# A change to a kernel

A Trainium2 kernel in raw Bass. Each change is traced through the code before it is run; then its result is given, and at the end why.

## The inputs

The reference program's inputs, by name, type and shape:

~~~text
x: float32 [64, 64, 256]
cond_512: float32 [64, 128]
itok_BxS_0_999: int32 [64, 64]
itok_BxS_0_4: int32 [64, 64]
cond_64: float32 [64, 64]
fside_Bx32_0: float32 [64, 32]
mask_BxS_ik0: int32 [64, 64]
L0_cond_down_project: float32 [256, 64]
L0_cond_down_gamma: float32 [128, 64]
L0_cond_down_beta: float32 [128, 64]
L0_cond_up_project: float32 [64, 256]
L0_cond_up_gamma: float32 [128, 256]
L0_cond_up_beta: float32 [128, 256]
L1_cond_W_dec: float32 [128, 7710]
L1_cond_b_dec: float32 [7710]
L1_cond_V: float32 [30, 256]
L2_cond_k_aff_w: float32 [256, 128]
L2_cond_k_aff_b: float32 [256]
L2_cond_k_w: float32 [256, 256]
L2_cond_k_b: float32 [256]
L2_cond_o_aff_w: float32 [256, 128]
L2_cond_o_aff_b: float32 [256]
L2_cond_o_w: float32 [256, 256]
L2_cond_o_b: float32 [256]
L3_cond_pw_g: float32 [250, 256]
L3_cond_pw_b: float32 [250, 256]
L3_cond_cp_g: float32 [5, 256]
L3_cond_cp_b: float32 [5, 256]
L3_cond_tm_g: float32 [5, 256]
L3_cond_tm_b: float32 [5, 256]
L3_cond_ms_g: float32 [3, 256]
L3_cond_ms_b: float32 [3, 256]
L3_cond_mem_W1: float32 [128, 256]
L3_cond_mem_b1: float32 [256]
L3_cond_mem_W2: float32 [256, 256]
L3_cond_mem_b2: float32 [256]
L3_cond_mem_g: float32 [256]
L3_cond_mem_be: float32 [256]
L3_cond_noi_W1: float32 [64, 256]
L3_cond_noi_b1: float32 [256]
L3_cond_noi_W2: float32 [256, 256]
L3_cond_noi_b2: float32 [256]
L3_cond_noi_g: float32 [256]
L3_cond_noi_be: float32 [256]
L3_cond_res_W1: float32 [32, 256]
L3_cond_res_b1: float32 [256]
L3_cond_res_W2: float32 [256, 256]
L3_cond_res_b2: float32 [256]
L3_cond_res_g: float32 [256]
L3_cond_res_be: float32 [256]
L3_cond_int_W1: float32 [1536, 256]
L3_cond_int_b1: float32 [256]
L3_cond_int_W2: float32 [256, 256]
L3_cond_int_b2: float32 [256]
L3_cond_int_g: float32 [256]
L3_cond_int_be: float32 [256]
L3_cond_aw: float32 [6]
~~~

## The kernel

This version passes the check below. Parts that the changes do not touch are left out, as marked.

~~~python
from contextlib import ExitStack
import concourse.bass as bass
from concourse import mybir
F32 = mybir.dt.float32
BF16 = mybir.dt.bfloat16
I32 = mybir.dt.int32
ALU = mybir.AluOpType
ACT = mybir.ActivationFunctionType
AX = mybir.AxisListType
B, S, D = 64, 64, 256
CB = 8
N = CB * S
NC = B // CB
NT = N // 128
NH, HD = 16, 16
H0 = 64
K1 = 30
NP = 3
TERMS = ((0, 0), (0, 1), (1, 0), (1, 1), (0, 2), (2, 0))
LN_EPS = 1e-5
DEMOD_EPS = 1e-8
SCALE = HD ** -0.5
QG = 16
MLPS = ("mem", "noi", "res")
def build(nc, t, out):
    ctx = ExitStack()
    with ctx:
        def sb(name, shape, dt=F32):
            return ctx.enter_context(nc.sbuf_tensor(name, shape, dt))
        def sem(name):
            return ctx.enter_context(nc.semaphore(name))
        ident = sb("ident", [128, 128])
        batch_eye = sb("batch_eye", [128, B])
        rowclass = sb("rowclass", [128, 1])
        neghalf = sb("neghalf", [128, 128])
        ones3 = sb("ones3", [3, 128], BF16)
        w_down = sb("w_down", [128, 2, 128])
        w_up = sb("w_up", [H0, D + H0])
# ... lines 39 to 43 left out
        v1 = sb("v1", [K1, D])
        kwT = sb("kwT", [128, 2, D])
        owT = sb("owT", [128, 2, D])
        style = sb("style", [128, 2, 2, B])
        demod = sb("demod", [128, 2, 2, B])
        cols = sb("cols", [128, 14])
        w1 = sb("w1", [128, 12, D])
        w2 = sb("w2", [128, 2, D])
        tables = sb("tables", [24, 4 * D], BF16)
        b2_parts = sb("b2_parts", [3, D], BF16)
        last_gb = sb("last_gb", [128, 2, D])
        vec_rows = sb("vec_rows", [B, D])
        pw_idx = sb("pw_idx", [128, NC * NT], I32)
        pw_now = sb("pw_now", [128, NT], I32)
        bd = sb("bd", [128, 128, NP, S], BF16)
        bd_f32 = bd[:, :, :, :].rearrange("p a c b -> p (a c b)").bitcast(F32)
        w_dec = bd_f32[:, 0:K1 * (D + 1)].rearrange("p (k i) -> p k i", k=K1)
        xin = sb("xin", [128, NT, D])
        xT = sb("xT", [128, 2, N])
# ... lines 63 to 66 left out
        x0 = sb("x0", [128, 2, N])
        u_chunk = sb("u_chunk", [128, 2, CB, 32])
        u1 = sb("u1", [K1, N])
        ys = sb("ys", [128, 2, N])
        x1 = sb("x1", [128, 2, N])
        kx = sb("kx", [128, 2, N])
# ... lines 73 to 76 left out
        ex = sb("ex", [128, NH, S])
        ep = sb("ep", [128, NH, NP, S], BF16)
        rz = sb("rz", [128, 4, QG])
        av = sb("av", [128, HD, S])
        attnT = sb("attnT", [128, 2, N])
        tT = sb("tT", [128, 2, N])
        tmp_o, th = tT, tT
        x1r = sb("x1r", [128, 2, N])
        x2T = sb("x2T", [128, 2, N])
        x2k = sb("x2k", [128, NT, D])
        stats = sb("stats", [128, 3, NT, 6])
        mv = sb("mv", [128, 3, NT, 2])
        ve = sb("ve", [128, 3, NT])
        rstd = sb("rstd", [128, 3, NT])
        xn = sb("xn", [128, NT, D])
        h1 = sb("h1", [128, NT, D])
        pwgb = sb("pwgb", [128, NT, 2 * D])
        xnT = sb("xnT", [128, 2, N])
        hnT = sb("hnT", [128, 2, N])
        idx_rows = sb("idx_rows", [24, N], I32)
        onehot = sb("onehot", [24, N], BF16)
# ... lines 98 to 107 stand in the diff
        dgam = xnT[:, 0, 192:256]
        dbet = xnT[:, 0, 256:320]
        bdec = xnT[:, 1, 0:60].rearrange("p (a k) -> p a k", a=2)
        bdec_last = xnT[0:K1, 1, 64:65]
        aw = xnT[:, 1, 72:78]
        awx = xnT[:, 1, 80:96]
        tabT = xnT[:, 1, 96:122].rearrange("p (a r) -> p a r", a=2)
        style2 = xnT[:, 1, 128:384].rearrange("p (l a b) -> p l a b", l=2, a=2)
        ugam = hnT[:, 0, 0:D]
# ... lines 117 to 140 stand in the diff
        P01, P23 = pp[:, 0:1024], pp[:, 1024:2048]
        P2, P3 = pp[:, 1024:1536], pp[:, 1536:2048]
        kx_dram = nc.dram_tensor("kx_dram", [CB, HD, NH, NP * S], BF16, kind="Internal").ap()
        av_dram = nc.dram_tensor("av_dram", [CB, NH, HD, S], F32, kind="Internal").ap()
# ... lines 145 to 160 stand in the diff
        d_td = sem("keys_loaded"); d_bdk = sem("key_blocks_loaded"); d_v = sem("values_loaded")
        d_exw = sem("exp_stored"); d_bde = sem("exp_blocks_loaded"); d_ow = sem("av_stored"); d_or = sem("attnT_loaded")
        d_idx = sem("indices_loaded"); d_pw = [sem(f"pw_gathered{i}") for i in range(NT)]; d_out = sem("out_stored")
        p_xT = sem("p_xT"); p_down = sem("p_down"); p_db = sem("p_db"); p_up = sem("p_up"); p_ub = sem("p_ub")
# ... lines 165 to 183 left out
        def after(eng, s, c, n=1):
            if isinstance(c, int) and c < 0:
                return
            eng.wait_ge(s, (c + 1) * n)
# ... lines 188 to 195 left out
        def by_batch2(ap):
# ... lines 197 to 205 stand in the diff
            step(NC - 1, NC - 2, NC - 3)
# ... lines 207 to 248 stand in the diff
                    sp.dma_start(u_chunk[:, :, :, :].rearrange("p i b k -> p i (b k)"),
                                 u_dram[:, :, bass.ds(a * CB * 32, CB * 32)]).then_inc(d_u, 16)
# ... lines 251 to 288 left out
                if a is not None:
# ... lines 290 to 295 stand in the diff
                                     td[r, :, :, :].rearrange("p h c s -> p h (c s)")).then_inc(d_bdk, 16)
# ... lines 297 to 308 left out
                if a is not None:
# ... lines 310 to 316 stand in the diff
            sp.wait_ge(d_ow, 16 * NC)
            sp.wait_ge(d_exw, 16 * NC)
        @block.gpsimd
        def _(gp):
# ... lines 321 to 324 left out
            gp.memset(vt[:, HD:HD + 1, 0:1, :], 1.0).then_inc(s_const, 1)
            gp.memset(vt[:, HD:HD + 1, 1:NP, :], 0.0).then_inc(s_const, 1)
            gp.memset(src5[:, 2 * D:3 * D], 0.0).then_inc(s_const, 1)
            gp.memset(src3[:, 0:2 * D], 0.0).then_inc(s_const, 1)
# ... lines 329 to 344 stand in the diff
                gp.tensor_scalar(ve[:, i, :], mv[:, i, :, 1], LN_EPS, None, ALU.add).then_inc(g_ve[i], 1)
# ... lines 346 to 351 stand in the diff
                                     per_batch2(style[:, 1, :, :], d), ALU.mult).then_inc(g_ao, 1)
                    after(gp, d_idx, d, 32)
                    after(gp, p_hid, d - 1)
                    settled(gp)
                    gp.tensor_scalar(onehot[:, :], idx_rows[:, :], rowclass[0:24, :], None, ALU.is_equal
                                     ).then_inc(g_oh, 1)
                    gp.tensor_copy(by_batch(ind[:, :]), per_batch(batch_eye[0:B, :], B, d)).then_inc(g_ind, 1)
                    rsqrt(0, d)
                    after(gp, v_xn, d, NT)
                    gp.tensor_tensor(x2k[:, :, :], x2k[:, :, :],
# ... lines 362 to 367 stand in the diff
                    gp.tensor_copy(pw_now[:, :], pw_idx[:, bass.ds(b * NT, NT)]).then_inc(g_pw, 1)
# ... lines 369 to 374 left out
                if d is not None:
                    rsqrt(2, d)
                    after(gp, v_yg, d)
                    after(gp, g_x2b, d)
# ... lines 379 to 385 stand in the diff
            pe.wait_ge(s_load, LOADED)
            pe.wait_ge(s_const, 12)
# ... lines 388 to 391 left out
            for l in range(2):
                for a in range(2):
                    q = 256 + 64 * (2 * l + a)
                    mm(ph[:, q:q + 64], affT[:, l, 128 * a:128 * a + 128], condT, start=True, stop=True)
# ... lines 396 to 452 stand in the diff
                        ins = mm(dst[:, 512 * o:512 * o + 512], w[:, k, 128 * o:128 * o + 128], x[:, k, :],
                                 start=(k == 0), stop=(k == 1))
                ins.then_inc(s, 1)
# ... lines 456 to 479 left out
            def values(q, b):
# ... lines 481 to 486 left out
                for g in range(QG):
                    o = 512 * (q % 2) + (HD + 1) * g
                    for n, (p, r) in enumerate(TERMS):
                        ins = mm(pk[:, o:o + HD + 1], bd[:, :, p, QG * q + g], vt[:, :, r, QG * q + g],
                                 start=(n == 0), stop=(n == len(TERMS) - 1))
                ins.then_inc(p_av, 1)
            def step(a, b, d):
                if a is not None:
# ... lines 495 to 505 stand in the diff
                    after(pe, v_av, b - 1, 4)
# ... lines 507 to 513 left out
                if a is not None:
                    after(pe, a_act0, a)
                    for o in range(2):
# ... lines 517 to 522 stand in the diff
                    after(pe, v_row_mid, a)
                    after(pe, v_t2, a)
                    for o in range(2):
# ... lines 526 to 534 stand in the diff
                    after(pe, d_u, a, 16)
                    for q in range(CB):
                        for k in range(2):
                            ins = mm(P2[0:32, S * q:S * q + S], u_chunk[:, k, q, :], x0[:, k, S * q:S * q + S],
                                     start=(k == 0), stop=(k == 1))
                    ins.then_inc(p_u, 1)
                if d is not None:
# ... lines 542 to 544 left out
                    for j in range(NT):
                        for f in range(2):
# ... lines 547 to 552 stand in the diff
                        q = 3 * D + 128 * o
                        mm(ph[:, 512 * o:512 * o + 512], tables[:, q:q + 128], onehot[:, :], start=True, stop=False,
# ... lines 555 to 604 left out
                if d is not None:
                    after(pe, v_hid, d)
                    for j in range(NT):
                        o = ph[:, D * j:D * j + D]
                        for k in range(2):
# ... lines 610 to 631 stand in the diff
                    fn(xT[:, :, :], halves(P01), ACT.Copy).then_inc(a_xT, 1)
                    after(act, v_t2, a)
                    fn(act0, t1, ACT.Relu).then_inc(a_act0, 1)
# ... lines 635 to 658 left out
                if d is not None:
                    after(act, p_hnT, d)
                    after(act, p_hid, d - 1)
                    fn(hnT[:, :, :], halves(P23), ACT.Copy).then_inc(a_hnT, 1)
                    after(act, p_hid, d)
# ... lines 664 to 670 stand in the diff
            seq = [0]
            def ordered(ins):
                seq[0] += 1
# ... lines 674 to 687 stand in the diff
            cp(ug[:, :, :], ph[:, 128:256].rearrange("p (a b) -> p a b", a=2))
            for l in range(2):
                for a in range(2):
                    q = 256 + 64 * (2 * l + a)
                    ts(style[:, l, a, :], ph[:, q:q + 64], cols[:, 4 * l + a:4 * l + a + 1], None, ALU.add)
# ... lines 693 to 758 stand in the diff
                after(ve_, v_bn[i], c, NT)
                settled(ve_)
                for j in range(NT):
                    ve_.bn_aggr(mv[:, i, j, :], stats[:, i, j, :]).then_inc(v_mv[i], 1)
# ... lines 763 to 768 left out
            def quotients(q, b):
# ... lines 770 to 773 left out
                ve_.reciprocal(rz[:, q, :], pkq[:, HD, :]).then_inc(v_rz, 1)
                ve_.wait_ge(v_rz, 4 * b + q + 1)
                tt(av[:, :, QG * q:QG * q + QG], pkq[:, 0:HD, :],
# ... lines 777 to 782 stand in the diff
                       per_batch(batch_eye[64:128, :], 64, a), ALU.mult).then_inc(v_row_in, 1)
                    tt(by_batch(t1), by_batch(P2[0:H0, :]), per_batch(dg[:, :], H0, a), ALU.mult
                       ).then_inc(v_t1, 1)
# ... lines 786 to 791 stand in the diff
                    tt(by_batch2(x0[:, :, :]), by_batch2(halves(P01)), per_batch2(ug[:, :, :], a), ALU.mult
# ... lines 793 to 795 left out
                if b is not None:
# ... lines 797 to 799 left out
                    after(ve_, v_max, b)
# ... lines 801 to 806 stand in the diff
                if b is not None:
                    after(ve_, a_ep0, b)
                    tt(ex[:, :, :], ex[:, :, :], ep[:, :, 0, :], ALU.subtract).then_inc(v_er, 1)
                if d is not None:
                    after(ve_, p_o, d)
                    tt(by_batch2(tmp_o[:, :, :]), by_batch2(halves(ph[:, :])), per_batch2(demod[:, 1, :, :], d),
                       ALU.mult).then_inc(v_o, 1)
                    after(ve_, v_o, d)
                    after(ve_, d_x1r, d, 16)
# ... lines 816 to 818 left out
                if b is not None:
# ... lines 820 to 825 stand in the diff
# ... lines 826 to 835 left out
                if d is not None:
# ... lines 837 to 843 left out
                    tt(h1[:, :, :], h1[:, :, :], pwgb[:, :, D:2 * D], ALU.add).then_inc(v_h1, 1)
                    after(ve_, v_h1, d)
                    moments(1, h1, d)
# ... lines 847 to 852 stand in the diff
# ... lines 853 to 883 left out
                if d is not None:
# ... lines 885 to 888 left out
# ... lines 889 to 895 stand in the diff
# ... lines 896 to 902 left out
    w_dec = g["L1_cond_W_dec"].reshape(128, D + 1, K1)
    b_dec = g["L1_cond_b_dec"].reshape(D + 1, K1)
    rowclass = np.zeros((128, 1), f)
# ... lines 906 to 910 left out
        "batch_eye": np.tile(np.eye(B, dtype=f), (2, 1)),
# ... lines 912 to 940 left out
~~~

## The check

Each version is built for the chip and then run in the instruction-level simulator with its race detector on. The run must end, and the outputs must be finite and agree with the reference within bounds. A version can fail by a data race, a semaphore race, a deadlock, NaN or inf, wrong values, a read of memory that it has not written, or a refusal by the build. The simulator fills memory that was never written with NaN and refuses most reads of bytes that still belong to an earlier tile. The race detector takes semaphore waits and drains, with what follows from them, as order. Queue order serves between TensorE's matmuls and transposes, except in the row-tile case below; on another engine it does not order a compute instruction's write after an earlier compute instruction's read, whatever the distance. It also counts as data races, when nothing orders them, two engines on one PSUM bank and 32-partition quadrant, reads included; two matmuls from different row tiles of one tiling mode into one bank and quadrant; and two Pool instructions in which different Q7 cores both read or both write the same 16 partitions, the cores being counted from each operand's start partition. A wait on an engine's compute instruction covers its earlier compute instructions. Most reads of SBUF or PSUM bytes last written under another tensor's name are refused, padding included.

## Change 1, to the kernel above

~~~diff
--- before.py
+++ after.py
@@ -98,10 +98,10 @@
         ind = sb("ind", [B, N])
         hid = sb("hid", [128, 2, N])
         yn = h1
-        ex_flat = ex[:, :, :].rearrange("p a b -> p (a b)")
-        av_flat = av[:, :, :].rearrange("p a b -> p (a b)")
-        u_pieces = [xT, x0, x1, ys]
-        u_piece = [u[:, :, :].rearrange("p a n -> p (a n)").rearrange("p (b k) -> p b k", k=32) for u in u_pieces]
+        def flat(ap):
+            return ap.rearrange("p a b -> p (a b)")
+        u_pieces = [flat(u[:, :, :]) for u in (kx, av, ex, attnT)]
+        u_piece = [u.rearrange("p (b k) -> p b k", k=32) for u in u_pieces]
         condT = xnT[:, 0, 0:B]
         c64T = xnT[0:64, 0, 64:64 + B]
         fsT = xnT[0:32, 0, 128:128 + B]
@@ -117,24 +117,25 @@
         ubet = hnT[:, 0, D:2 * D]
         affT = hnT[:, 1, :].rearrange("p (l i) -> p l i", l=2)
         mw1 = {"mem": hid[:, 0, 0:D], "noi": hid[0:64, 0, D:2 * D], "res": hid[0:32, 1, 0:D]}
+        ep_f32 = ep[:, :, :, :].rearrange("p a b c -> p (a b c)").bitcast(F32)
         mw2 = {"mem": tmp_o[:, 0, :].rearrange("p (k j) -> p k j", k=2),
                "noi": tmp_o[:, 1, :].rearrange("p (k j) -> p k j", k=2),
-               "res": x2T[:, 0, :].rearrange("p (k j) -> p k j", k=2)}
+               "res": ep_f32[:, 0:2 * D].rearrange("p (k j) -> p k j", k=2)}
         sq = x1r[:, :, :].rearrange("p l (k o) -> p l k o", k=2)
-        rows = pwgb[0:B, :, :].rearrange("p a b -> p (a b)")[:, 0:6 * D].rearrange("p (r j) -> p r j", r=6)
-        rows2 = attnT[0:B, :, :].rearrange("p a b -> p (a b)").rearrange("p (r j) -> p r j", r=4)
-        mx = ex_flat[:, 0:384].rearrange("p (m a b) -> p m a b", m=3, a=2)
-        mth = ex_flat[:, 384:768].rearrange("p (m a b) -> p m a b", m=3, a=2)
+        rows = flat(pwgb[0:B, :, :])[:, 0:6 * D].rearrange("p (r j) -> p r j", r=6)
+        rows2 = h1[0:B, :, :]
+        mx = flat(ex[:, :, :])[:, 0:384].rearrange("p (m a b) -> p m a b", m=3, a=2)
+        mth = flat(ex[:, :, :])[:, 384:768].rearrange("p (m a b) -> p m a b", m=3, a=2)
         mvec = xn[0:B, 0:3, :]
-        mvT = av_flat[:, 0:384].rearrange("p (m a b) -> p m a b", m=3, a=2)
-        src5 = ep[0:5, :, :, :].rearrange("p a b c -> p (a b c)").bitcast(F32)[:, 0:4 * D]
-        src3 = x2k[0:3, :, :].rearrange("p a b -> p (a b)")
-        parts5 = h1[0:5, :, :].rearrange("p a b -> p (a b)").bitcast(BF16)[:, 0:2048].rearrange("p (s c) -> p s c", s=2)
-        parts5l = av_flat[0:5, 384:896].bitcast(BF16)
-        parts3 = kx[0:3, :, :].rearrange("p a b -> p (a b)").bitcast(BF16).rearrange("p (s c) -> p s c", s=2)
+        mvT = flat(x1r[:, :, :])[:, 0:384].rearrange("p (m a b) -> p m a b", m=3, a=2)
+        src5 = flat(x2T[0:5, :, :])
+        src3 = flat(x2k[0:3, :, :])
+        parts5 = flat(hid[0:5, :, :]).bitcast(BF16).rearrange("p (s c) -> p s c", s=2)
+        parts5l = tT[0:5, 0, :].bitcast(BF16)
+        parts3 = flat(hnT[0:3, :, :]).bitcast(BF16).rearrange("p (s c) -> p s c", s=2)
         parts3l = ind[0:3, :].bitcast(BF16)
-        b2src = idx_rows[0:1, 0:D].bitcast(F32)
-        b2p = x2T[0:1, 1, 0:3 * D // 2].bitcast(BF16).rearrange("p (s c) -> p s c", s=3)
+        b2src = x2k[32:33, 0, :]
+        b2p = flat(x2k[32:33, :, :])[:, D:D + 3 * D // 2].bitcast(BF16).rearrange("p (s c) -> p s c", s=3)
         pp = ctx.enter_context(nc.psum_tensor("pp", [128, 4 * 512], F32))
         ph = ctx.enter_context(nc.psum_tensor("ph", [128, 1024], F32))
         pk = ctx.enter_context(nc.psum_tensor("pk", [128, 1024], F32))
@@ -145,16 +146,17 @@
         ex_dram = nc.dram_tensor("ex_dram", [CB, NH, NH, NP * S], BF16, kind="Internal").ap()
         u_dram = nc.dram_tensor("u_dram", [128, 2, B * 32], F32, kind="Internal").ap()
         x1_dram = nc.dram_tensor("x1_dram", [128, NC, 2 * N], F32, kind="Internal").ap()
-        s_load = sem("setup_loaded"); s_wdec = sem("w_dec_loaded"); s_const = sem("constants_set")
-        s_tab = sem("tables_moved"); s_zero = sem("bd_zeroed"); s_ready = sem("setup_done")
+        s_load = sem("first_loads"); s_late = sem("late_loads"); s_wdec = sem("w_dec_loaded")
+        s_const = sem("constants_set"); s_tab = sem("tables_moved"); s_zero = sem("bd_zeroed")
         s_settled = sem("settled")
-        ps_par = sem("ps_params"); ps_u0 = sem("ps_u_half0"); ps_u1 = sem("ps_u_half1"); ps_mh = sem("ps_mlp_hidden")
+        ps_par = sem("ps_params"); ps_u = sem("ps_u_parts"); ps_mh = sem("ps_mlp_hidden")
         ps_ss = sem("ps_demod_sums"); ps_h2 = sem("ps_mlp_out"); ps_vT = sem("ps_mlp_out_T"); ps_vec = sem("ps_vec")
         ps_tb = sem("ps_table_shifts")
         vs_par = sem("vs_params"); vs_sq = sem("vs_squares"); vs_ss = sem("vs_demod_sums"); vs_aw = sem("vs_aw")
-        vs_w1 = sem("vs_w1_scaled"); vs_mlp = sem("vs_mlp_hidden"); vs_u = sem("vs_u"); d_usave = sem("u_saved"); d_u = sem("u_chunk_loaded"); vs_mv = sem("vs_mlp_variance")
+        vs_w1 = sem("vs_w1_scaled"); vs_mlp = sem("vs_mlp_hidden"); vs_u = sem("vs_u"); d_usave = sem("u_saved")
+        d_u = sem("u_chunk_loaded"); vs_mv = sem("vs_mlp_variance")
         vs_vec = sem("vs_mlp_out"); vs_vT = sem("vs_mlp_out_T"); vs_row = sem("vs_vec_rows")
-        vs_parts = sem("vs_parts"); vs_seq = sem("vs_seq")
+        vs_parts = sem("vs_parts"); vs_seq = sem("vs_seq"); vs_last = sem("vs_setup_done")
         as_aw = sem("as_aw_exp"); as_mx = sem("as_mlp_pre"); as_mth = sem("as_mlp_tanh")
         gs_dem = sem("gs_demod"); gs_rs = sem("gs_mlp_rstd"); g_pw = sem("g_pw_now")
         d_x = sem("x_loaded"); d_x1w = sem("x1_stored"); d_x1r = sem("x1_back"); d_kxw = sem("kx_stored")
@@ -197,9 +199,15 @@
             return ap.rearrange("p a (b s) -> p a b s", s=S)
         def halves(ap):
             return ap.rearrange("p (a n) -> p a n", a=2)
-        def stages(step, eng):
+        def first(c):
+            return isinstance(c, int) and c == 0
+        def stages(step, eng, networks=None, small_tables=None):
             step(0, None, None)
+            if networks:
+                networks()
             step(1, 0, None)
+            if small_tables:
+                small_tables()
             step(2, 1, 0)
             with eng.Fori(3, NC - 1) as i:
                 step(i, i - 1, i - 2)
@@ -207,42 +215,47 @@
             step(None, NC - 1, NC - 2)
             step(None, None, NC - 1)
         block = ctx.enter_context(nc.Block())
-        setup_loads = (
-            (condT, t["condT"]), (c64T, t["c64T"]), (fsT, t["fsT"]),
-            (dgam, t["dgam"]), (dbet, t["dbet"]), (ugam, t["ugam"]), (ubet, t["ubet"]),
+        first_loads = (
+            (condT, t["condT"]), (dgam, t["dgam"]), (dbet, t["dbet"]), (ugam, t["ugam"]), (ubet, t["ubet"]),
             (affT[:, 0, :], t["kaffT"]), (affT[:, 1, :], t["oaffT"]), (cols[:, :], t["cols"]),
-            (bdec, t["bdec"]), (bdec_last, t["bdec_last"]), (v1[:, :], t["V"]),
-            (ident[:, :], t["ident"]),
-            (batch_eye[:, :], t["batch_eye"]), (rowclass[:, :], t["rowclass"]),
-            (w_down[:, :, 0:H0], t["down"]), (w_up[:, 0:D], t["up"]),
-            (kwT[:, :, :], t["kwT"]), (owT[:, :, :], t["owT"]),
+            (bdec_last, t["bdec_last"]), (ident[:, :], t["ident"]), (batch_eye[:, :], t["batch_eye"]),
+            (w_down[:, :, 0:H0], t["down"]), (bdec, t["bdec"]),
+            (w_up[:, 0:D], t["up"]), (kwT[:, :, :], t["kwT"]), (owT[:, :, :], t["owT"]), (v1[:, :], t["V"]))
+        late_loads = (
+            (c64T, t["c64T"]), (fsT, t["fsT"]), (aw, t["aw"].broadcast_to([128, 6])),
             (mw1["mem"], t["mem_W1"]), (mw1["noi"], t["noi_W1"]), (mw1["res"], t["res_W1"]),
-            (aw, t["aw"].broadcast_to([128, 6])), (tabT, t["tabT"]),
             (mw2["mem"], t["mem_W2"]), (mw2["noi"], t["noi_W2"]), (mw2["res"], t["res_W2"]),
             (rows, t["rows"][0:1, 0:6, :].broadcast_to([B, 6, D])),
             (rows2, t["rows"][0:1, 6:10, :].broadcast_to([B, 4, D])),
-            (w1[:, :, :], t["w1"]), (w2[:, :, :], t["w2"]),
-            (last_gb[:, :, :], t["last_gb"].broadcast_to([128, 2, D])),
+            (w1[:, :, :], t["w1"]), (w2[:, :, :], t["w2"]), (tabT, t["tabT"]),
             (src5[:, 0:D], t["cp_g"]), (src5[:, D:2 * D], t["tm_g"]), (src3[:, 2 * D:3 * D], t["ms_g"]),
-            (b2src, t["b2"]), (pw_idx[:, :], t["pw_idx"]))
-        LOADED = 16 * len(setup_loads)
+            (b2src, t["b2"]), (pw_idx[:, :], t["pw_idx"]), (rowclass[:, :], t["rowclass"]),
+            (last_gb[:, :, :], t["last_gb"].broadcast_to([128, 2, D])))
+        LOADED, LATE = 16 * len(first_loads), 16 * len(late_loads)
         @block.sync
         def _(sp):
+            for dst, src in first_loads[:9]:
+                sp.dma_start(dst, src).then_inc(s_load, 16)
             sp.dma_start(w_dec, t["w_dec"]).then_inc(s_wdec, 16)
-            for dst, src in setup_loads:
+            for dst, src in first_loads[9:]:
                 sp.dma_start(dst, src).then_inc(s_load, 16)
             sp.dma_start(xin[:, :, :], t["x"][:, 0:NT, :]).then_inc(d_x, 16)
-            sp.wait_ge(vs_parts, 1)
-            for s in range(3):
-                sp.dma_start(tables[5 * s:5 * s + 5, :], parts5[:, s, :] if s < 2 else parts5l).then_inc(s_tab, 16)
-                sp.dma_start(tables[15 + 3 * s:18 + 3 * s, :], parts3[:, s, :] if s < 2 else parts3l).then_inc(s_tab, 16)
-                sp.dma_start(b2_parts[s:s + 1, :], b2p[:, s, :]).then_inc(s_tab, 16)
+            for dst, src in late_loads:
+                sp.dma_start(dst, src).then_inc(s_late, 16)
+            sp.wait_ge(s_const, 12)
             for i in range(4):
-                sp.wait_ge(vs_u, i + 1)
-                sp.wait_ge(s_const, 12)
-                sp.dma_start(u_dram[:, i // 2, 1024 * (i % 2):1024 * (i % 2) + 1024], u_pieces[i][:, :, :].rearrange("p a n -> p (a n)")).then_inc(d_usave, 16)
-            sp.wait_ge(s_ready, 1)
-            sp.wait_ge(s_zero, 1)
+                sp.wait_ge(vs_u, 4 * (i // 2) + 4)
+                sp.dma_start(u_dram[:, i // 2, 1024 * (i % 2):1024 * (i % 2) + 1024], u_pieces[i]
+                             ).then_inc(d_usave, 16)
+            sp.wait_ge(d_usave, 64)
+            def small_tables():
+                sp.wait_ge(vs_parts, 1)
+                for s in range(3):
+                    sp.dma_start(tables[5 * s:5 * s + 5, :], parts5[:, s, :] if s < 2 else parts5l
+                                 ).then_inc(s_tab, 16)
+                    sp.dma_start(tables[15 + 3 * s:18 + 3 * s, :], parts3[:, s, :] if s < 2 else parts3l
+                                 ).then_inc(s_tab, 16)
+                    sp.dma_start(b2_parts[s:s + 1, :], b2p[:, s, :]).then_inc(s_tab, 16)
             def step(a, b, d):
                 if a is not None:
                     after(sp, p_u, a - 1)
@@ -290,6 +303,8 @@
                     after(sp, d_td, a, 16)
                     settled(sp)
                     after(sp, p_av, a - 1, 4)
+                    if first(a):
+                        sp.wait_ge(s_zero, 1)
                     for q in range(CB):
                         r = slice(16 * q, 16 * q + 16)
                         sp.dma_start(bd[r, r, :, :].rearrange("p h c s -> p h (c s)"),
@@ -310,7 +325,7 @@
                     for q in range(CB):
                         sp.dma_start(vt[16 * q:16 * q + 16, 0:HD, :, :].rearrange("p d c s -> p d (c s)"),
                                      kx_dram[q].rearrange("d h s -> h d s")).then_inc(d_v, 16)
-            stages(step, sp)
+            stages(step, sp, small_tables=small_tables)
             sp.wait_ge(d_out, 16 * NC)
             sp.wait_ge(d_x1w, 16 * NC)
             sp.wait_ge(d_kxw, 32 * NC)
@@ -329,16 +344,9 @@
             for i in range(4):
                 gp.memset(u_piece[i][:, :, K1:32], 0.0).then_inc(s_const, 1)
             gp.wait_ge(s_const, 12)
-            gp.wait_ge(vs_ss, 1)
-            dm = demod[:, :, :, :].rearrange("p l a b -> p (l a b)")
-            for l in range(2):
-                q = dm[:, 128 * l:128 * l + 128]
-                gp.tensor_tensor(q, q, neghalf[:, :], ALU.pow).then_inc(gs_dem, 1)
-            gp.wait_ge(vs_mv, 1)
-            gp.tensor_tensor(rstd[0:B, 0, 0:3], ve[0:B, 0, 0:3], neghalf[0:B, 0:3], ALU.pow).then_inc(gs_rs, 1)
-            gp.wait_ge(ps_u1, 1)
-            gp.memset(bd_f32, 0.0).then_inc(s_zero, 1)
-            gp.wait_ge(s_ready, 1)
+            def networks():
+                gp.wait_ge(vs_mv, 1)
+                gp.tensor_tensor(rstd[0:B, 0, 0:3], ve[0:B, 0, 0:3], neghalf[0:B, 0:3], ALU.pow).then_inc(gs_rs, 1)
             def rsqrt(i, c):
                 after(gp, v_mv[i], c, NT)
                 settled(gp)
@@ -346,6 +354,15 @@
                 after(gp, g_ve[i], c)
                 gp.tensor_tensor(rstd[:, i, :], ve[:, i, :], neghalf[:, 0:NT], ALU.pow).then_inc(g_rs[i], 1)
             def step(a, b, d):
+                if a is not None:
+                    if first(a):
+                        gp.wait_ge(vs_ss, 1)
+                    q = demod[:, :, :, bass.ds(a * CB, CB)]
+                    gp.tensor_tensor(q, q, neghalf[:, 0:4 * CB].rearrange("p (l a b) -> p l a b", l=2, a=2), ALU.pow
+                                     ).then_inc(gs_dem, 1)
+                    if first(a):
+                        gp.wait_ge(ps_u, 4)
+                        gp.memset(bd_f32, 0.0).then_inc(s_zero, 1)
                 if d is not None:
                     after(gp, d_or, d, 32)
                     gp.tensor_tensor(by_batch2(attnT[:, :, :]), by_batch2(attnT[:, :, :]),
@@ -362,6 +379,10 @@
                                      last_gb[:, 1:2, :].to_broadcast([128, NT, D]), ALU.add).then_inc(g_x2b, 1)
                     rsqrt(1, d)
                 if b is not None:
+                    if first(b):
+                        gp.wait_ge(vs_mv, 1)
+                        gp.wait_ge(vs_vec, 1)
+                        gp.wait_ge(s_late, LATE)
                     after(gp, v_h1, b - 1)
                     for j in range(NT):
                         after(gp, d_pw[j], b - 1, 16)
@@ -379,7 +400,7 @@
                     gp.tensor_tensor(yn[:, :, :], yn[:, :, :], x2k[:, :, :], ALU.add).then_inc(g_y, 1)
                     after(gp, g_y, d)
                     gp.dma_start(out[:, bass.ds(d * NT, NT), :], yn[:, :, :]).then_inc(d_out, 16)
-            stages(step, gp)
+            stages(step, gp, networks=networks)
         @block.tensor
         def _(pe):
             mm, tr = pe.matmul, pe.transpose
@@ -396,57 +417,62 @@
             mm(ph[64:128, 576:832], condT, ubet, start=True, stop=True)
             pe.wait_ge(s_wdec, 16)
             mm(ph[0:K1, 512:576], w_dec[:, :, D], condT, start=True, stop=True).then_inc(ps_par, 1)
-            for m, (name, s) in enumerate(zip(MLPS, (condT, c64T, fsT))):
-                for a in range(2):
-                    q = 64 * (2 * m + a)
-                    x = mm(pk[:, q:q + 64], mw1[name][:, 128 * a:128 * a + 128], s, start=True, stop=True)
-            x.then_inc(ps_mh, 1)
-            for k in range(K1):
-                x = mm(pp[:, 64 * k:64 * k + 64], w_dec[:, k, 0:128], condT, start=True, stop=True)
-            x.then_inc(ps_u0, 1)
-            pe.wait_ge(vs_sq, 1)
-            for l in range(2):
-                for a in range(2):
-                    q = 512 + 64 * (2 * l + a)
+            def first_factor(i):
+                bank, ks = (pk, range(0, 16)) if i % 2 == 0 else (ph, range(16, K1))
+                if i == 1:
+                    pe.wait_ge(vs_par, 1)
+                if i >= 2:
+                    pe.wait_ge(vs_u, 2 * i - 2)
+                for n, k in enumerate(ks):
+                    ins = mm(bank[:, 64 * n:64 * n + 64], w_dec[:, k, 128 * (i // 2):128 * (i // 2) + 128], condT,
+                             start=True, stop=True)
+                ins.then_inc(ps_u, 1)
+            def demod_sums():
+                pe.wait_ge(vs_sq, 2)
+                pe.wait_ge(vs_u, 6)
+                for l in range(2):
+                    for a in range(2):
+                        q = 64 * (2 * l + a)
+                        for k in range(2):
+                            ins = mm(pk[:, q:q + 64], sq[:, l, k, 128 * a:128 * a + 128], style2[:, l, k, :],
+                                     start=(k == 0), stop=(k == 1))
+                ins.then_inc(ps_ss, 1)
+            def networks():
+                pe.wait_ge(s_late, LATE)
+                pe.wait_ge(vs_ss, 1)
+                for m, (name, s) in enumerate(zip(MLPS, (condT, c64T, fsT))):
+                    for a in range(2):
+                        q = 64 * (2 * m + a)
+                        ins = mm(pk[:, q:q + 64], mw1[name][:, 128 * a:128 * a + 128], s, start=True, stop=True)
+                ins.then_inc(ps_mh, 1)
+                pe.wait_ge(vs_mlp, 1)
+                pe.wait_ge(vs_u, 8)
+                for m, name in enumerate(MLPS):
                     for k in range(2):
-                        x = mm(pk[:, q:q + 64], sq[:, l, k, 128 * a:128 * a + 128], style2[:, l, k, :],
-                               start=(k == 0), stop=(k == 1))
-            x.then_inc(ps_ss, 1)
-            pe.wait_ge(vs_mlp, 1)
-            pe.wait_ge(vs_par, 1)
-            for m, name in enumerate(MLPS):
+                        ins = mm(ph[0:B, 256 * m:256 * m + 256], mx[:, m, k, :], mw2[name][:, k, :],
+                                 start=(k == 0), stop=(k == 1))
+                ins.then_inc(ps_h2, 1)
+                pe.wait_ge(vs_vec, 1)
+                for m in range(3):
+                    for a in range(2):
+                        q = 64 * (2 * m + a)
+                        ins = tr(ph[:, q:q + 64], mvec[:, m, 128 * a:128 * a + 128], ident[0:B, 0:B])
+                ins.then_inc(ps_vT, 1)
+            def small_tables():
+                pe.wait_ge(vs_vT, 1)
+                pe.wait_ge(vs_w1, 1)
+                for n, (lo, hi, blk) in enumerate(((0, 5, 0), (5, 10, 2))):
+                    for k in range(2):
+                        mm(ph[0:5, 0:D], tabT[:, k, lo:hi], w1[:, blk + k, :],
+                           start=(n == 0 and k == 0), stop=(n == 1 and k == 1))
                 for k in range(2):
-                    x = mm(ph[0:B, 256 * m:256 * m + 256], mx[:, m, k, :], mw2[name][:, k, :],
-                           start=(k == 0), stop=(k == 1))
-            x.then_inc(ps_h2, 1)
-            pe.wait_ge(vs_vec, 1)
-            for m in range(3):
-                for a in range(2):
-                    q = 64 * (2 * m + a)
-                    x = tr(pk[:, q:q + 64], mvec[:, m, 128 * a:128 * a + 128], ident[0:B, 0:B])
-            x.then_inc(ps_vT, 1)
-            pe.wait_ge(vs_w1, 1)
-            for n, (lo, hi, blk) in enumerate(((0, 5, 0), (5, 10, 2))):
-                for k in range(2):
-                    mm(ph[0:5, 0:D], tabT[:, k, lo:hi], w1[:, blk + k, :],
-                       start=(n == 0 and k == 0), stop=(n == 1 and k == 1))
-            for k in range(2):
-                x = mm(ph[0:3, 512:512 + D], tabT[:, k, 10:13], w1[:, 10 + k, :], start=(k == 0), stop=(k == 1))
-            x.then_inc(ps_tb, 1)
-            pe.wait_ge(vs_vT, 1)
-            pe.wait_ge(vs_ss, 1)
-            for m in range(3):
-                for k in range(2):
-                    x = mm(pk[0:B, 512:768], mvT[:, m, k, :], w1[:, 4 + 2 * m + k, :],
-                           start=(m == 0 and k == 0), stop=(m == 2 and k == 1))
-            x.then_inc(ps_vec, 1)
-            pe.wait_ge(vs_row, 1)
-            pe.wait_ge(vs_parts, 1)
-            for k in range(K1):
-                o = pk[:, 64 * k:64 * k + 64] if k < 16 else ph[:, 64 * (k - 16):64 * (k - 16) + 64]
-                x = mm(o, w_dec[:, k, 128:256], condT, start=True, stop=True)
-            x.then_inc(ps_u1, 1)
-            pe.wait_ge(s_ready, 1)
+                    ins = mm(ph[0:3, D:2 * D], tabT[:, k, 10:13], w1[:, 10 + k, :], start=(k == 0), stop=(k == 1))
+                ins.then_inc(ps_tb, 1)
+                for m in range(3):
+                    for k in range(2):
+                        ins = mm(ph[0:B, 512:768], mvT[:, m, k, :], w1[:, 4 + 2 * m + k, :],
+                                 start=(m == 0 and k == 0), stop=(m == 2 and k == 1))
+                ins.then_inc(ps_vec, 1)
             def proj(dst, w, x, s):
                 for o in range(2):
                     for k in range(2):
@@ -495,11 +521,15 @@
                     after(pe, d_x, a, 16)
                     after(pe, v_hT, a - 3)
                     turn(P01, xin, p_xT)
+                    if first(a):
+                        first_factor(0)
                     after(pe, a_xT, a)
                     after(pe, a_hnT, a - 3)
                     for k in range(2):
                         ins = mm(P2, w_down[:, k, :], xT[:, k, :], start=(k == 0), stop=(k == 1))
                     ins.then_inc(p_down, 1)
+                    if first(a):
+                        first_factor(1)
                 if b is not None:
                     after(pe, d_td, b, 16)
                     after(pe, d_bdk, b, 128)
@@ -517,6 +547,8 @@
                         mm(P01[:, 512 * o:512 * o + 512], w_up[:, 128 * o:128 * o + 128], act0,
                            start=True, stop=True)
                     mm(P2[64:128, :], w_up[:, D:D + H0], act0, start=True, stop=True).then_inc(p_up, 1)
+                    if first(a):
+                        first_factor(2)
                 if b is not None:
                     scores(40, S, b)
                 if a is not None:
@@ -526,9 +558,14 @@
                         ins = mm(P23[:, 512 * o:512 * o + 512], ub_rows[64:128, 128 * o:128 * o + 128], row_mid,
                                  start=True, stop=True)
                     ins.then_inc(p_ub, 1)
+                    if first(a):
+                        first_factor(3)
+                        demod_sums()
                 if d is not None:
                     after(pe, g_ao, d)
                     after(pe, v_yn, d - 1, NT)
+                    if first(d):
+                        pe.wait_ge(vs_row, 1)
                     proj(ph, owT, attnT, p_o)
                 if a is not None:
                     after(pe, v_x0, a)
@@ -547,6 +584,9 @@
                             q = D * j + 128 * f
                             ins = tr(P01[:, q:q + 128], x2T[:, f, 128 * j:128 * j + 128], ident[:, :])
                     ins.then_inc(p_x2k, 1)
+                    if first(d):
+                        pe.wait_ge(s_tab, 9 * 16)
+                        pe.wait_ge(vs_last, 1)
                     after(pe, g_ind, d)
                     after(pe, g_oh, d)
                     for o in range(2):
@@ -610,22 +650,21 @@
                             mm(o, hid[:, k, 128 * j:128 * j + 128], w2[:, k, :], start=(k == 0), stop=False)
                         ins = mm(o, ones3[:, :], b2_parts[:, :], start=False, stop=True)
                     ins.then_inc(p_y, 1)
-            stages(step, pe)
+            stages(step, pe, networks, small_tables)
         @block.scalar
         def _(act):
             fn = act.activation
-            act.wait_ge(vs_aw, 2)
-            fn(awx[:, 0:6], aw, ACT.Exp).then_inc(as_aw, 1)
-            act.wait_ge(s_load, LOADED)
-            act.wait_ge(ps_mh, 1)
-            for m in range(3):
-                for a in range(2):
-                    q = 64 * (2 * m + a)
-                    fn(mx[:, m, a, :], pk[:, q:q + 64], ACT.Identity, bias=cols[:, 8 + 2 * m + a:9 + 2 * m + a]
-                       ).then_inc(as_mx, 1)
-            act.wait_ge(as_mx, 6)
-            fn(mth, mx, ACT.Tanh, scale=0.5).then_inc(as_mth, 1)
-            act.wait_ge(s_ready, 1)
+            def networks():
+                act.wait_ge(vs_aw, 2)
+                fn(awx[:, 0:6], aw, ACT.Exp).then_inc(as_aw, 1)
+                act.wait_ge(ps_mh, 1)
+                for m in range(3):
+                    for a in range(2):
+                        q = 64 * (2 * m + a)
+                        fn(mx[:, m, a, :], pk[:, q:q + 64], ACT.Identity, bias=cols[:, 8 + 2 * m + a:9 + 2 * m + a]
+                           ).then_inc(as_mx, 1)
+                act.wait_ge(as_mx, 6)
+                fn(mth, mx, ACT.Tanh, scale=0.5).then_inc(as_mth, 1)
             def step(a, b, d):
                 if a is not None:
                     after(act, p_xT, a)
@@ -664,7 +703,7 @@
                     after(act, p_y, d - 1)
                     fn(th[:, :, :], halves(ph[:, :]), ACT.Tanh, scale=0.5).then_inc(a_th, 1)
                     fn(hid[:, :, :], halves(ph[:, :]), ACT.Copy).then_inc(a_hid, 1)
-            stages(step, act)
+            stages(step, act, networks)
         @block.vector
         def _(ve_):
             tt, ts, stt, cp = ve_.tensor_tensor, ve_.tensor_scalar, ve_.scalar_tensor_tensor, ve_.tensor_copy
@@ -674,14 +713,8 @@
                 ins.then_inc(vs_seq, 1)
                 ve_.wait_ge(vs_seq, seq[0])
             ve_.wait_ge(s_load, LOADED)
-            ordered(ve_.tensor_reduce(awx[:, 8:9], aw, AX.X, ALU.max))
-            ts(aw, aw, awx[:, 8:9], None, ALU.subtract).then_inc(vs_aw, 2)
             tt(sq[:, 0, :, :], kwT[:, :, :], kwT[:, :, :], ALU.mult)
-            ordered(tt(sq[:, 1, :, :], owT[:, :, :], owT[:, :, :], ALU.mult))
-            ve_.wait_ge(as_aw, 1)
-            ordered(ve_.reduce_sum(awx[:, 9:10], awx[:, 0:6], AX.X))
-            ordered(ve_.reciprocal(awx[:, 10:11], awx[:, 9:10]))
-            ordered(ts(awx[:, 0:6], awx[:, 0:6], awx[:, 10:11], None, ALU.mult))
+            tt(sq[:, 1, :, :], owT[:, :, :], owT[:, :, :], ALU.mult).then_inc(vs_sq, 1)
             ve_.wait_ge(ps_par, 1)
             cp(dg[:, :], ph[0:H0, 0:64])
             cp(db_rows[64:128, :], ph[64:128, 64:128])
@@ -693,66 +726,66 @@
             cp(ub_rows[64:128, :], ph[64:128, 576:832])
             ts(u_last[:, :], ph[0:K1, 512:576], bdec_last, None, ALU.add).then_inc(vs_par, 1)
             ve_.wait_ge(vs_par, 1)
-            ordered(tt(style2, style[:, :, :, :], style[:, :, :, :], ALU.mult))
-            ve_.nop().then_inc(vs_sq, 1)
-            ve_.wait_ge(as_mth, 1)
-            ordered(stt(mx, mth, 1.0, mx, ALU.add, ALU.mult))
-            ts(mx, mx, 0.5, None, ALU.mult).then_inc(vs_mlp, 1)
-            ve_.wait_ge(ps_u0, 1)
-            bd0, bd1 = bdec[:, 0, :].unsqueeze(1), bdec[:, 1, :].unsqueeze(1)
-            for i in range(2):
-                r = slice(32 * i, 32 * i + 32)
-                tt(u_piece[i][:, :, 0:K1], pp[:, 0:64 * K1].rearrange("p (k b) -> p b k", b=B)[:, r, :],
-                   bd0.to_broadcast([128, 32, K1]), ALU.add).then_inc(vs_u, 1)
-            ve_.wait_ge(ps_ss, 1)
-            ts(demod[:, :, :, :], pk[:, 512:768].rearrange("p (l a b) -> p l a b", l=2, a=2), DEMOD_EPS, None,
-               ALU.add).then_inc(vs_ss, 1)
-            ve_.wait_ge(ps_h2, 1)
-            ordered(tt(mvec, ph[0:B, 0:768].rearrange("p (m j) -> p m j", m=3), rows[:, 0:3, :], ALU.add))
-            for m in range(3):
-                ordered(ve_.bn_stats(stats[0:B, 0, m, :], mvec[:, m, :]))
-                ordered(ve_.bn_aggr(mv[0:B, 0, m, :], stats[0:B, 0, m, :]))
-            ts(ve[0:B, 0, 0:3], mv[0:B, 0, 0:3, 1], LN_EPS, None, ALU.add).then_inc(vs_mv, 1)
-            for m in range(6):
-                ts(w1[:, 2 * m:2 * m + 2, :], w1[:, 2 * m:2 * m + 2, :], awx[:, m:m + 1], None, ALU.mult)
-            ordered(ts(w2[:, :, :], w2[:, :, :], 0.5, None, ALU.mult))
-            ve_.nop().then_inc(vs_w1, 1)
-            ve_.wait_ge(gs_rs, 1)
-            for m in range(3):
-                ordered(ts(mvec[:, m, :], mvec[:, m, :], mv[0:B, 0, m, 0:1], rstd[0:B, 0, m:m + 1],
-                           ALU.subtract, ALU.mult))
-            ordered(tt(mvec, mvec, rows[:, 3:6, :], ALU.mult))
-            tt(mvec, mvec, rows2[:, 0:3, :], ALU.add).then_inc(vs_vec, 1)
-            ve_.wait_ge(ps_vT, 1)
-            cp(mvT, pk[:, 0:384].rearrange("p (m a b) -> p m a b", m=3, a=2)).then_inc(vs_vT, 1)
-            ve_.wait_ge(ps_tb, 1)
-            cp(src5[:, 3 * D:4 * D], ph[0:5, 0:D])
-            ordered(cp(src3[:, 3 * D:4 * D], ph[0:3, 512:512 + D]))
-            for src, dst in ((src5, (parts5[:, 0, :], parts5[:, 1, :], parts5l)),
-                             (src3, (parts3[:, 0, :], parts3[:, 1, :], parts3l)),
-                             (b2src, (b2p[:, 0, :], b2p[:, 1, :], b2p[:, 2, :]))):
+            tt(style2, style[:, :, :, :], style[:, :, :, :], ALU.mult).then_inc(vs_sq, 1)
+            def first_factor(i):
+                bank, k0, k1 = (pk, 0, 16) if i % 2 == 0 else (ph, 16, K1)
+                ve_.wait_ge(ps_u, i + 1)
+                src = bank[:, 0:64 * (k1 - k0)].rearrange("p (k b) -> p b k", b=B)
+                for j in range(2):
+                    tt(u_piece[2 * (i // 2) + j][:, :, k0:k1], src[:, 32 * j:32 * j + 32, :],
+                       bdec[:, i // 2, k0:k1].unsqueeze(1).to_broadcast([128, 32, k1 - k0]), ALU.add
+                       ).then_inc(vs_u, 1)
+            def demod_sums():
+                ve_.wait_ge(ps_ss, 1)
+                ts(demod[:, :, :, :], pk[:, 0:256].rearrange("p (l a b) -> p l a b", l=2, a=2), DEMOD_EPS, None,
+                   ALU.add).then_inc(vs_ss, 1)
+            def networks():
+                ve_.wait_ge(s_late, LATE)
+                ordered(ve_.tensor_reduce(awx[:, 8:9], aw, AX.X, ALU.max))
+                ts(aw, aw, awx[:, 8:9], None, ALU.subtract).then_inc(vs_aw, 2)
+                ve_.wait_ge(as_aw, 1)
+                ordered(ve_.reduce_sum(awx[:, 9:10], awx[:, 0:6], AX.X))
+                ordered(ve_.reciprocal(awx[:, 10:11], awx[:, 9:10]))
+                ordered(ts(awx[:, 0:6], awx[:, 0:6], awx[:, 10:11], None, ALU.mult))
+                ve_.wait_ge(as_mth, 1)
+                ordered(stt(mx, mth, 1.0, mx, ALU.add, ALU.mult))
+                ts(mx, mx, 0.5, None, ALU.mult).then_inc(vs_mlp, 1)
+                for m in range(6):
+                    ts(w1[:, 2 * m:2 * m + 2, :], w1[:, 2 * m:2 * m + 2, :], awx[:, m:m + 1], None, ALU.mult)
+                ts(w2[:, :, :], w2[:, :, :], 0.5, None, ALU.mult).then_inc(vs_w1, 1)
+                ve_.wait_ge(ps_h2, 1)
+                ordered(tt(mvec, ph[0:B, 0:768].rearrange("p (m j) -> p m j", m=3), rows[:, 0:3, :], ALU.add))
+                for m in range(3):
+                    ordered(ve_.bn_stats(stats[0:B, 0, m, :], mvec[:, m, :]))
+                for m in range(3):
+                    ordered(ve_.bn_aggr(mv[0:B, 0, m, :], stats[0:B, 0, m, :]))
+                ts(ve[0:B, 0, 0:3], mv[0:B, 0, 0:3, 1], LN_EPS, None, ALU.add).then_inc(vs_mv, 1)
+                ve_.wait_ge(gs_rs, 1)
+                for m in range(3):
+                    ordered(ts(mvec[:, m, :], mvec[:, m, :], mv[0:B, 0, m, 0:1], rstd[0:B, 0, m:m + 1],
+                               ALU.subtract, ALU.mult))
+                ordered(tt(mvec, mvec, rows[:, 3:6, :], ALU.mult))
+                tt(mvec, mvec, rows2[:, 0:3, :], ALU.add).then_inc(vs_vec, 1)
+                ve_.wait_ge(ps_vT, 1)
+                cp(mvT, ph[:, 0:384].rearrange("p (m a b) -> p m a b", m=3, a=2)).then_inc(vs_vT, 1)
+            def small_tables():
+                ve_.wait_ge(ps_vec, 1)
+                tt(vec_rows[:, :], ph[0:B, 512:768], rows2[:, 3, :], ALU.add)
+                cp(src5[:, 3 * D:4 * D], ph[0:5, 0:D])
+                cp(src3[:, 3 * D:4 * D], ph[0:3, D:2 * D]).then_inc(vs_row, 1)
+                ve_.wait_ge(vs_row, 1)
+                work = ((src5, (parts5[:, 0, :], parts5[:, 1, :], parts5l)),
+                        (src3, (parts3[:, 0, :], parts3[:, 1, :], parts3l)),
+                        (b2src, (b2p[:, 0, :], b2p[:, 1, :], b2p[:, 2, :])))
                 for s in range(3):
-                    ordered(cp(dst[s], src))
-                    if s < 2:
-                        ordered(tt(src, src, dst[s], ALU.subtract))
-            ve_.nop().then_inc(vs_parts, 1)
-            ve_.wait_ge(ps_vec, 1)
-            tt(vec_rows[:, :], pk[0:B, 512:768], rows2[:, 3, :], ALU.add).then_inc(vs_row, 1)
-            ordered(tt(w1[:, 4:6, :], w1[:, 4:6, :], w1[:, 6:8, :], ALU.add))
-            ordered(tt(w1[:, 4:6, :], w1[:, 4:6, :], w1[:, 8:10, :], ALU.add))
-            ve_.wait_ge(ps_u1, 1)
-            for i in range(2):
-                r = slice(32 * i, 32 * i + 32)
-                tt(u_piece[2 + i][:, :, 0:16], pk[:, :].rearrange("p (k b) -> p b k", b=B)[:, r, :],
-                   bd1[:, :, 0:16].to_broadcast([128, 32, 16]), ALU.add).then_inc(vs_seq, 1)
-                seq[0] += 1
-                tt(u_piece[2 + i][:, :, 16:K1], ph[:, 0:64 * (K1 - 16)].rearrange("p (k b) -> p b k", b=B)[:, r, :],
-                   bd1[:, :, 16:K1].to_broadcast([128, 32, K1 - 16]), ALU.add).then_inc(vs_u, 1)
-            ve_.wait_ge(d_usave, 64)
-            ve_.wait_ge(s_tab, 9 * 16)
-            ve_.wait_ge(gs_dem, 2)
-            ve_.nop().then_inc(s_ready, 1)
-            ve_.wait_ge(s_ready, 1)
+                    for src, dst in work:
+                        ordered(cp(dst[s], src))
+                    for src, dst in work:
+                        if s < 2:
+                            ordered(tt(src, src, dst[s], ALU.subtract))
+                ve_.nop().then_inc(vs_parts, 1)
+                ordered(tt(w1[:, 4:6, :], w1[:, 4:6, :], w1[:, 6:8, :], ALU.add))
+                tt(w1[:, 4:6, :], w1[:, 4:6, :], w1[:, 8:10, :], ALU.add).then_inc(vs_last, 1)
             def moments(i, src, c):
                 for j in range(NT):
                     ve_.bn_stats(stats[:, i, j, :], src[:, j, :]).then_inc(v_bn[i], 1)
@@ -777,6 +810,8 @@
                    rz[:, q:q + 1, :].to_broadcast([128, HD, QG]), ALU.mult).then_inc(v_av, 1)
             def step(a, b, d):
                 if a is not None:
+                    if first(a):
+                        first_factor(0)
                     after(ve_, p_down, a)
                     after(ve_, a_act0, a - 1)
                     tt(by_batch(row_in), by_batch(P2[64:128, :]),
@@ -786,6 +821,8 @@
                     after(ve_, p_db, a)
                     after(ve_, v_t1, a)
                     tt(t1, t1, P3[0:H0, :], ALU.add).then_inc(v_t2, 1)
+                    if first(a):
+                        first_factor(1)
                     after(ve_, p_up, a)
                     tt(by_batch(row_mid), by_batch(P2[64:128, :]), per_batch(batch_eye[64:128, :], B, a), ALU.mult
                        ).then_inc(v_row_mid, 1)
@@ -801,6 +838,8 @@
                     tt(ex[:, :, :].rearrange("p h s -> p s h"), pk[:, :].rearrange("p (s h) -> p s h", h=NH),
                        rowmax[:, :].unsqueeze(2).to_broadcast([128, S, NH]), ALU.subtract).then_inc(v_dif, 1)
                 if a is not None:
+                    if first(a):
+                        first_factor(2)
                     after(ve_, p_ub, a)
                     after(ve_, v_x0a, a)
                     tt(x0[:, :, :], x0[:, :, :], halves(P23), ALU.add).then_inc(v_x0, 1)
@@ -820,6 +859,9 @@
                     after(ve_, a_ep1, b)
                     tt(ep[:, :, 2, :], ex[:, :, :], ep[:, :, 1, :], ALU.subtract).then_inc(v_ep, 1)
                 if a is not None:
+                    if first(a):
+                        first_factor(3)
+                        demod_sums()
                     after(ve_, p_u, a)
                     tt(by_batch(u1[:, :]), by_batch(P2[0:K1, :]), per_batch(u_last[:, :], K1, a), ALU.add
                        ).then_inc(v_u1, 1)
@@ -847,6 +889,9 @@
                 if a is not None:
                     after(ve_, p_kx, a)
                     after(ve_, v_kp, a - 1)
+                    after(ve_, gs_dem, a)
+                    if first(a):
+                        ve_.wait_ge(d_usave, 64)
                     tt(by_batch2(kx[:, :, :]), by_batch2(halves(P23)), per_batch2(demod[:, 0, :, :], a), ALU.mult
                        ).then_inc(v_kx, 1)
                 if b is not None:
@@ -889,7 +934,7 @@
                     after(ve_, v_yn, d, NT)
                     tt(yn[:, :, :], yn[:, :, :], last_gb[:, 0:1, :].to_broadcast([128, NT, D]), ALU.mult
                        ).then_inc(v_yg, 1)
-            stages(step, ve_)
+            stages(step, ve_, networks, small_tables)
 def kernel(**inputs):
     import numpy as np
     import concourse.bacc as bacc
~~~

### Trace

1. The hunks in order.
- Scratch: `u_pieces` become `kx`, `av`, `ex`, `attnT`; `mw2["res"]` goes to `ep`, `rows2` to `h1`, `mvT` to `x1r`, `src5` to `x2T`, `parts5` to `hid`, `parts5l` to `tT`, `parts3` to `hnT`, `b2src`/`b2p` to `x2k` partition 32; `parts3l` stays in `ind`.
- Semaphores: `s_ready`, `ps_u0`, `ps_u1` go; `s_late`, `ps_u`, `vs_last` come.
- `stages` gains `networks` after step 0 and `small_tables` after step (1, 0, None); `first()` is added.
- Loads are split into first and late. SP saves u, then enters the steps; its `small_tables` issues the nine `s_tab` DMAs. It waits `s_zero` before filling `bd`.
- Pool: demod pow per chunk, `bd` memset in step 0, waits at the first b.
- PE: `first_factor`, `demod_sums`, `networks`, `small_tables`; at first d it waits `vs_row`, then `s_tab` and `vs_last`.
- ACT: only `networks`. Vector: the matching functions, and `d_usave` before `kx`.

2. Shapes. `kx`, `av`, `ex`, `attnT` each have 1024 fp32 per partition, viewed as 32 x 32. `src5` needs 4D = 1024 and `x2T` has 2*512. `hid[0:5]` as BF16 gives 2048 = 2 x 1024. `tT[0:5, 0, :]` gives 1024 BF16. `b2p` takes 384 fp32 = 3 x 256 BF16, beyond `b2src`'s 256. The `ep_f32` slice takes 512 of 1536. Both inputs of the b2 subtract start at partition 32, one quadrant. All of these are legal.

3. Does the PE/Vector interleave in step 0 deadlock or reuse a bank early? PE `first_factor(0)` fills `pk`; (1) fills `ph` after `vs_par`; (2) waits `vs_u` 2; (3) waits 4; `demod_sums` waits 6. Vector adds 2 per call: 2, 4, 6, 8. Vector's call (1) comes before its `p_up` wait, and call (2) before `p_ub`, while PE issues part 2 after `p_up` and part 3 after `p_ub`, needing only 4. Every wait is met. `ps_u` runs 1 to 4 against `i + 1`. `networks` takes `pk` after `vs_ss` and `ph` after `vs_u` 8.

4. Do the u saves finish before their sources are overwritten? SP waits 4, 4, 8, 8 on `vs_u` and `s_const` 12. `kx` is guarded by `ve_.wait_ge(d_usave, 64)`. `ex` is overwritten by ACT as `mx`. ACT waits `vs_aw` 2, which Vector raises in `networks`, after its own step 0 with that `d_usave` wait. SP itself waits 64 before reading `u_dram`. That path is ordered.

5. `w_dec` aliases `bd`. Pool zeroes it after `ps_u` 4, the last factor matmul, and SP waits `s_zero` before its first block DMA. The pow on slice `a*CB` of 8 batches signals `gs_dem` once per chunk; Vector asks for a+1. The operands are both [128, 2, 2, 8]. This holds for chunk 0, a loop chunk and chunk 7.

6. `rows` in `pwgb`: at first b Pool waits `vs_mv` and `vs_vec`, which follow the last reads of `rows`. `mw2["res"]` in `ep` and `mx` in `ex` are read by PE before `ps_h2`, and Vector passes `ps_h2` before step (1, 0). ACT's read of `pk` is covered for PE through `as_mx`, `as_mth`, `vs_mlp`. `rows2` in `h1` is last read before `vs_row`, which Vector waits on.

7. PE `small_tables` writes `ph[0:5, 0:256]`, `ph[0:3, 256:512]` and `ph[0:64, 512:768]`. The first two share a bank, but each group finishes before the next starts, and clearing bits leaves the data. Vector reads after `ps_vec`; PE's first `proj(ph, ...)` waits `vs_row`. No bank conflict arises.

8. Who waits for the table DMAs? They read `hid`, `tT`, `hnT`, `ind` and `x2k`. Before the change, Vector's `ve_.wait_ge(s_tab, 9 * 16)` stood before `s_ready`, which all the other engines awaited. Now the only printed wait is PE's `pe.wait_ge(s_tab, 9 * 16)`, at first d, after the `x2T` transposes that increment `p_x2k`.

9. `hid` closes: ACT copies into it after PE's first-d hidden-layer matmuls, which follow that wait.

10. `tT` in step (2, 1, 0): Vector does `after(ve_, p_o, d)` and writes `tmp_o`, which is `tT`, so it covers partitions 0 to 4 of row 0, the bytes of `parts5l`. `p_o` comes from `proj(ph, owT, attnT, p_o)`, behind `g_ao`, `v_yn` (skipped at d = 0) and `vs_row`. `vs_row` precedes even the conversion into parts. `g_ao` follows `d_or`. None of them waits for `s_tab`. The DMA `tables[10:15] <- parts5l` is thus still free to be reading when Vector overwrites it.

11. Does SP's queue order supply it? SP issues these DMAs before the `attnT` load that raises `d_or`. The Trainium skill's DMA page says completion is not FIFO per issuing engine, and only the full 16 shows that a DMA's data has landed. On those two statements alone, SP's queue order is not shown to let `d_or` stand for `s_tab`. The SP lines of step d are left out, but the new SP `small_tables` ends without a wait.

12. `ind` is a second case. Pool at d = 0 waits `d_or`, `d_idx`, skips `p_hid`, passes `settled` (body left out), then copies into `by_batch(ind[:, :])` over all 64 partitions. `parts3l` is `ind[0:3, :]`, read by the DMA into `tables[21:24]`. PE waits for `g_ind` after its own `s_tab` wait, which orders PE, not Pool.

13. `x2k` is possibly a third: its refill follows `p_x2k`, which PE signals before waiting `s_tab`, while `b2p` lies in `x2k[32:33]`. The refill line itself is left out.

14. Weighing. The step-0 pipeline, u saves and PSUM reuse close. The `s_tab` wait was moved to PE alone, which protects the readers of `tables`, not every writer of the DMA sources. In simulated time the table DMAs probably finish first, so values would be right, but the detector needs an ordering edge. The forecast is a data race first met in step (2, 1, 0): Pool's write of `ind` or Vector's write of `tmp_o` against the SP DMA reading `parts3l` or `parts5l`. The remaining doubt is an unseen wait in the omitted SP lines or in `settled`.

Verdict before the run: it fails with a data race (chance of passing: 17 in 100).

### Result

The version failed with a data race.

~~~text
RaceCondition: Single-core race (core 0)
WRITE(ind) without proper synchronization with prior op WRITE(ind) which is Pool instruction #30, but this WRITE is only synchronized with Pool instructions through #21.
Prior Instruction I-512 :  PL TensorCopy out=[dt.float32@ind_set:[[512, 64], [1, 512]]] in=[dt.float32@batch_eye_set:[[64, 64], [1, 8], [0, 64]]]  update:S[g_ind]++1
Current Instruction I-5846 : DVE TensorCopy wait:S[vs_seq]>=29 out=[dt.bfloat16@ind_set:[[1024, 3], [1, 1024]]] in=[dt.float32@x2k_set:[[1024, 3], [1, 1024]]]  update:S[vs_seq]++1
~~~

## Trying a fix

Step 12 names the missing Pool edge, but its DMA read is not the reported pair. I-512 is Pool's #30, the first-d `tensor_copy` into `ind`; I-5846 is Vector's later copy of `src3` into `parts3l`, ordered only through Pool #21. After step (1, 0, None), Pool can pass `d_or` and `d_idx` while Vector is still in `small_tables`. The change removed the `s_ready` wait that held Pool. Pool needs `s_tab` 144: those DMAs follow `vs_parts`, so it orders both Vector's write and the DMA read. The same slip leaves `parts5l` in `tT` exposed (step 10). Moving PE's `s_tab` wait before `p_o` guards Vector's `tT` write and, through `p_x2k`, the likely `x2k` refill.

~~~diff
--- before.py
+++ after.py
@@ -370,4 +370,6 @@
                     after(gp, d_idx, d, 32)
                     after(gp, p_hid, d - 1)
+                    if first(d):
+                        gp.wait_ge(s_tab, 9 * 16)
                     settled(gp)
                     gp.tensor_scalar(onehot[:, :], idx_rows[:, :], rowclass[0:24, :], None, ALU.is_equal
@@ -567,4 +569,5 @@
                     if first(d):
                         pe.wait_ge(vs_row, 1)
+                        pe.wait_ge(s_tab, 9 * 16)
                     proj(ph, owT, attnT, p_o)
                 if a is not None:
@@ -586,5 +589,4 @@
                     ins.then_inc(p_x2k, 1)
                     if first(d):
-                        pe.wait_ge(s_tab, 9 * 16)
                         pe.wait_ge(vs_last, 1)
                     after(pe, g_ind, d)
~~~

Nine DMAs add 16 each, so 144 is reachable. SP issues them before its first d; `vs_parts` needs only the networks and small-table work that Pool and PE have already passed, so neither wait closes a cycle. Both writes into `ind` and the DMA read become ordered, as does `tT`. The main risk is another scratch overlap hidden by this early race, in lines left out. Chance of passing: 77 in 100.

The patched version passed the check.

The run confirms that the patched version ends with no race reported; it was not run on a chip. The patch cures the `ind` fault. The PE hunk was not tested alone, and its cover for `x2k` guesses at left-out lines. "`vs_parts` needs only" is false: Vector and PE run step (1, 0, None) first. First-d overlap of `onehot` and `proj` with the table DMAs is given up; Vector could wait before `tmp_o` instead.

## Why change 1 failed

The check's rule decides the case: two engines' writes of the same bytes need a wait, or what follows from one, between them. `parts3l` is `ind[0:3, :]`, and Pool has no `small_tables` that would hold it back. Before the change Pool waited `s_ready`, which Vector raised only after `ve_.wait_ge(s_tab, 9 * 16)`.

A chip would be harmed: the engines run independently, so chunk 0's indicator rows 0 to 2 can be overwritten by table pieces, or the pieces by the indicator (not run).

The trace in hindsight. Steps 8 and 12 decided it: the `s_tab` wait left to PE alone, and Pool's unguarded copy into `ind`. They named the DMA read as the other side; the reported one is Vector's earlier conversion write.

Step 11 is false: "SP issues these DMAs before the `attnT` load that raises `d_or`". Pool had passed `d_or` before Vector's conversion, so that load cannot stand behind SP's `vs_parts` wait; the SP lines were left out. Step 14 is false: "In simulated time the table DMAs probably finish first". Pool wrote before they could start.

The doubt about `settled` is closed for `ind`. Step 10's `tT` hazard is closed in the patched version through `p_o`. Step 13 rests on left-out lines; PE's earlier wait likely covers it through `p_x2k`.

To carry over. When a setup-wide gate is removed and scratch is aliased onto loop buffers, check for each engine's first loop write that waits, direct or through other engines, order it after every setup access of those bytes, DMA reads included, especially on an engine that takes no part in that setup phase.
